# A change to a kernel

A Trainium2 kernel in raw Bass. Each change is traced through the code before it is run; then its result is given, and at the end why.

## The inputs

The reference program's inputs, by name, type and shape:

~~~text
x: float32 [128, 128, 128]
adj: float32 [128, 128, 128]
L0_gnn_W_q: float32 [128, 128]
L0_gnn_W_k: float32 [128, 128]
L0_gnn_W_v: float32 [128, 128]
L0_gnn_W_e: float32 [8, 1]
L0_gnn_W_o: float32 [128, 128]
L1_gnn_w_se: float32 [3, 128]
L1_gnn_b_se: float32 [3]
L1_gnn_conv1_w: float32 [128, 128, 1]
L1_gnn_bn1_g: float32 [128]
L1_gnn_bn1_b: float32 [128]
L1_gnn_bn1_m: float32 [128]
L1_gnn_bn1_v: float32 [128]
L1_gnn_conv2_w: float32 [128, 128, 17]
L1_gnn_bn2_g: float32 [128]
L1_gnn_bn2_b: float32 [128]
L1_gnn_bn2_m: float32 [128]
L1_gnn_bn2_v: float32 [128]
L1_gnn_w_msg: float32 [128, 128]
L1_gnn_b_msg: float32 [128]
L1_gnn_w_ih: float32 [384, 256]
L1_gnn_b_ih: float32 [384]
L1_gnn_w_hh: float32 [384, 128]
L1_gnn_b_hh: float32 [384]
L2_gnn_W_w: float32 [128, 128]
L2_gnn_W_b: float32 [128]
L2_gnn_a_w: float32 [256]
L2_gnn_a_b: float32 [1]
L3_gnn_W: float32 [128, 128]
L3_gnn_a: float32 [4, 64]
~~~

## The kernel

This version passes the check below. Parts that the changes do not touch are left out, as marked.

~~~python
from contextlib import ExitStack
import concourse.bass as bass
from concourse import mybir
F32 = mybir.dt.float32
BF16 = mybir.dt.bfloat16
ALU = mybir.AluOpType
ACT = mybir.ActivationFunctionType
AX = mybir.AxisListType.X
N = 128
GB = 4
W = GB * N
GROUPS = N // GB
H0, D0 = 8, 16
H3, D3 = 4, 32
TAPS, PAD = 17, 8
Q = N // 4
QP = Q + PAD // 2
EPS = 1e-5
NEG0 = -1.0e30
NEG3 = -9.0e15
SLOPE = 0.2
NS = 3
KS = 3 * NS
HC = N + 2
GC = N + H3
DMA = 16
(C_G1, C_B1, C_M1, C_V1, C_G2, C_B2, C_M2, C_V2, C_BIR, C_BIZ, C_BIN, C_BHR, C_BHZ, C_BHN, C_A1, C_A2,
 C_WB) = range(17)
NCOL = 17
R_WE, R_BM, R_WB, R_AB = 0, H0, H0 + N, H0 + 2 * N
NROW = H0 + 2 * N + 1
WQ, WK, WV, WO, W1, WM, WL2, WL2N, WL3, WL3T, WHH = (N * i for i in range(11))
WIC, WIN, WC2 = N * 13, N * 16, N * 19
NMAT = N * (19 + TAPS)
def build(nc, x_n, x_t, adj_n, adj_t, mats, wse, cols, rows, bse, att3, out):
    with ExitStack() as ctx:
        def sb(name, shape, dt=F32):
            return ctx.enter_context(nc.sbuf_tensor(name, shape, dt))
        def ps(name, shape, dt=F32):
            return ctx.enter_context(nc.psum_tensor(name, shape, dt))
        def sem(name):
            return ctx.enter_context(nc.semaphore(name))
        wm = sb("wm", [128, NMAT])
# ... lines 44 to 63 left out
        l3w = sb("l3w", [128, GC])
# ... lines 65 to 70 left out
        xt = [sb(f"xt{p}", [128, W]) for p in range(2)]
# ... lines 72 to 127 left out
        x3 = [sb(f"x3{p}", [128, W]) for p in range(2)]
        x3T = sb("x3T", [128, W])
        h3 = sb("h3", [128, GB, GC])
        z3 = sb("z3", [128, 2, W])
        l3 = sb("l3", [128, 2, W])
        nm3 = sb("nm3", [128, 2, GB])
        e3 = sb("e3", [128, 2, W])
        sum3 = sb("sum3", [128, 2, GB])
        rec3 = sb("rec3", [128, 2, GB])
        p3 = sb("p3", [128, 2, W])
        pT3 = sb("pT3", [128, 2, W])
        o3T = sb("o3T", [128, W])
# ... lines 140 to 145 left out
        S = [ps("S0", [128, W]), ps("S1", [128, W])]
        T = ps("T", [128, W])
        O = ps("O", [128, W])
        M = ps("M", [128, 2, W])
        L = ps("L", [128, 2, W])
# ... lines 151 to 169 left out
        def g(t, b):
            return t[:, b * N:(b + 1) * N]
        def per(t):
            return t.rearrange("p (b n) -> p b n", b=GB)
        def phases(t):
            return t.rearrange("p (b c r) -> p c b r", b=GB, c=4)
        def wide(s):
            return s.unsqueeze(2).broadcast_to([128, GB, N])
        def wait(eng, s, value):
            if isinstance(value, int) and value <= 0:
                return
            eng.wait_ge(s, value)
        def phases_of(t):
            return [not isinstance(t, int) or 0 <= t - d < GROUPS for d in (0, 1, 2, 3, 4, -1)]
        def steps(eng, step):
            for t in range(6):
                step(t // 2, t % 2, phases_of(t))
            with eng.Fori(3, GROUPS // 2 - 1) as k:
                step(k, 0, [True] * 6)
                step(k, 1, [True] * 6)
            for t in range(GROUPS - 2, GROUPS + 4):
                step(t // 2, t % 2, phases_of(t))
        block = ctx.enter_context(nc.Block())
        @block.sync
        def _(sp):
            def load(t, p):
                for dst, src in ((xt, x_t), (an, adj_n), (xn, x_n)):
                    sp.dma_start(dst[p][:, :], src[:, bass.ds(t * W, W)]).then_inc(loaded[p], DMA)
            def load_t(t, p):
                sp.dma_start(at[p][:, :], adj_t[:, bass.ds(t * W, W)]).then_inc(loaded_t[p], DMA)
            def load_t_next(t, p):
                sp.wait_ge(q["num_ps"], t - 1)
                load_t(t, p)
            def load_next(t, p):
                sp.wait_ge(q["v_ps"], t + 1)
                sp.wait_ge(q["res0_done"], t + 1)
                sp.wait_ge(q["mask3_ready"], t + 1)
                load(t + 2, p)
            def store(t, p):
                sp.wait_ge(ln_out[3], t + 1)
                sp.dma_start(out[:, bass.ds(t * W, W)], xo[p][:, :]).then_inc(stored[p], DMA)
            sp.dma_start(wm[:, 0:WIC], mats[:, 0:WIC]).then_inc(q["wload"], DMA)
            load(0, 0)
            sp.dma_start(col[:, :], cols).then_inc(q["wcol"], DMA)
# ... lines 214 to 217 left out
            for h in range(H3):
                for j in range(2):
                    sp.dma_start(att[h * D3:(h + 1) * D3, j * H3 + h:j * H3 + h + 1],
                                 att3[h, j * D3:(j + 1) * D3].rearrange("(d o) -> d o", o=1))\
                        .then_inc(q["wcol"], DMA)
            sp.dma_start(wm[:, WIC:NMAT], mats[:, WIC:NMAT]).then_inc(q["wload"], DMA)
            load(1, 1)
            load_t(0, 0)
# ... lines 226 to 240 left out
            for t in range(GROUPS - 3, GROUPS):
                store(t, t % 2)
            sp.wait_ge(stored[0], DMA * GROUPS // 2)
            sp.wait_ge(stored[1], DMA * GROUPS // 2)
        @block.gpsimd
        def _(pool):
# ... lines 247 to 277 left out
            def rsqrt(i, u):
                pool.wait_ge(ln_aggr[i], u + 1)
                pool.tensor_tensor(veps[i][:, :], meanv[i][:, :, 1], eps4[:, :], ALU.add)\
                    .then_inc(ln_veps[i], 1)
                pool.wait_ge(ln_veps[i], u + 1)
                pool.tensor_tensor(rstd[i][:, :], veps[i][:, :], neghalf[:, :], ALU.pow)\
                    .then_inc(ln_rstd[i], 1)
            def k_heads(s):
                wait(pool, q["qk_ps"], 8 * s)
                pool.wait_ge(q["kT_ready"], s + 1)
                pool.tensor_tensor(kh[:, 0, :], kT[:, :], headm[:, 0:1].broadcast_to([128, W]), ALU.mult)\
                    .then_inc(q["kh_ready"], 1)
            def k_heads_rest(s, heads):
                for h in heads:
                    pool.tensor_scalar(kh[:, h, :], kT[:, :], headm[:, h:h + 1], 1.0, ALU.mult, ALU.mult)\
                        .then_inc(q["kh_ready"], 1)
            def step(k, p, phases_now):
                l0, l1, l2, l3, l3e, ahead = phases_now
                t = 2 * k + p
                m, u = t - 1, t - 2
                if l3e:
                    rsqrt(3, t - 4)
                if l1:
                    pool.wait_ge(q["hp_ready"], m + 1)
                    wait(pool, q["c2_ps"], m)
                    e, o = xs[:, 6:8], xs[:, 4:6]
                    tt = pool.tensor_tensor
                    tt(xs[:, 0:2].rearrange("p y b i -> p (y b i)"), e.rearrange("p y b i -> p (y b i)"),
                       o.rearrange("p y b i -> p (y b i)"), ALU.subtract)
                    tt(xs[:, 2], e[:, 1], o[:, 0], ALU.subtract)
                    tt(xs[:, 3, :, 0:QP - 1], e[:, 0, :, 1:QP], o[:, 1, :, 0:QP - 1], ALU.subtract)\
                        .then_inc(q["x1_ready"], 1)
                    pool.wait_ge(q["x1_ready"], m + 1)
                    x2l = xs[:, 0:6].rearrange("p (k y) b i -> p k y b i", y=2)
                    tt(xd[:, :, :, :], x2l[:, :, 0], x2l[:, :, 1], ALU.subtract)
                    tt(xf[:, :, :, 0:QP - 1], x2l[:, :, 0, :, 1:QP], x2l[:, :, 1, :, 0:QP - 1], ALU.subtract)\
                        .then_inc(q["x2_ready"], 1)
                if l2:
                    rsqrt(2, u)
                if l1:
                    pool.wait_ge(loaded_t[1 - p], (k + p) * DMA)
                    pool.wait_ge(q["em_ready"], m + 1)
                    wait(pool, q["nmp_ps"], m)
                    pool.tensor_tensor(aT[:, :], em[:, :], at[1 - p][:, :], ALU.mult).then_inc(q["aT_done"], 1)
                if l1:
                    pool.wait_ge(q["n_ready"], m + 1)
                    wait(pool, q["y_done"], m)
                    pool.tensor_tensor(dx[:, :], x1T[:, :], nT[:, :], ALU.subtract)
                    pool.tensor_tensor(nx[:, :], x1T[:, :], nT[:, :], ALU.add).then_inc(q["dx_done"], 1)
                if l0:
                    rsqrt(0, t)
                if ahead:
                    k_heads(t + 1)
                    k_heads_rest(t + 1, range(1, 4))
                if l1:
                    rsqrt(1, m)
                if ahead:
                    k_heads_rest(t + 1, range(4, H0))
            k_heads(0)
            k_heads_rest(0, range(1, H0))
            steps(pool, step)
        @block.tensor
        def _(pe):
            mm = nc.tensor.matmul
            pe.wait_ge(q["ones_set"], 1)
            pe.wait_ge(q["wcol"], 12 * DMA)
            pe.wait_ge(q["wload"], 2 * DMA)
            mm(M[:, 0, 0:NROW - 1], ones[0:1, :], row[:, 0:NROW - 1], start=True, stop=True)\
                .then_inc(q["rows_ps"], 1)
            mm(M[0:1, 1, 0:2], col[:, C_WB:C_WB + 1], col[:, C_A1:C_A2 + 1], start=True, stop=True)\
                .then_inc(q["brow_ps"], 1)
            mm(L[:, 0, 0:2], wm[:, WL2N:WL2N + N], col[:, C_A1:C_A2 + 1], start=True, stop=True)
            mm(S[0][:, 0:2 * H3], wm[:, WL3T:WL3T + N], att[:, :], start=True, stop=True).then_inc(q["wa_ps"], 1)
            pe.wait_ge(q["brow_set"], 1)
            mm(S[1][:, 0:2], ones[0:1, :], brow[:, :], start=True, stop=True).then_inc(q["bl2_ps"], 1)
            pe.wait_ge(q["prep"], 1)
            def transpose4(dst, src):
                for b in range(GB):
                    last = nc.tensor.transpose(g(dst, b), g(src, b), ident[:, :])
                return last
            def project(s, p, k):
                pe.wait_ge(loaded[p], (k + 1) * 3 * DMA)
                wait(pe, q["sc_ready"], 8 * s)
                wait(pe, q["pT3_ready"], H3 * (s - 3))
                mm(S[0][:, :], wm[:, WQ:WQ + N], xt[p][:, :], start=True, stop=True).then_inc(q["q_ps"], 1)
                mm(S[1][:, :], wm[:, WK:WK + N], xt[p][:, :], start=True, stop=True).then_inc(q["k_ps"], 1)
            def project_v(s, p):
                wait(pe, q["res0_done"], s)
                for b in range(GB):
                    last = mm(g(T, b), g(xt[p], b), wm[:, WV:WV + N], start=True, stop=True)
                last.then_inc(q["v_ps"], 1)
            def scores(s, h):
                if h == 0:
                    pe.wait_ge(q["mask0_ready"], s + 1)
                    pe.wait_ge(q["qT_ready"], s + 1)
                pe.wait_ge(q["kh_ready"], 8 * s + h + 1)
                wait(pe, q["sc_ready"], 8 * s + h - 1)
                mm(S[h % 2][:, :], identb[:, :], mask0[:, :], start=True, stop=False, skip_group_check=True)
                for b in range(GB):
                    last = mm(g(S[h % 2], b), g(qT, b), g(kh[:, h, :], b), start=False, stop=True,
                              skip_group_check=True)
                last.then_inc(q["qk_ps"], 1)
            def probs_T(s, h):
                pe.wait_ge(q["p_ready"], 8 * s + h + 1)
                wait(pe, q["pT_ready"], 8 * s + h)
                if h == 0:
                    pe.wait_ge(q["v_ready"], s + 1)
                transpose4(T, p0[:, h % 2, :]).then_inc(q["tr_ps"], 1)
            def values(s, h):
                pe.wait_ge(q["pT_ready"], 8 * s + h + 1)
                if h == 0:
                    wait(pe, q["oT_ready"], s)
                r = slice(32 * (h // 2), 32 * (h // 2) + 32)
                for b in range(GB):
                    c = (b * H0 + h) * 32
                    last = mm(O[r, b * N:(b + 1) * N], vpad[:, c:c + 32], g(pT0[:, h % 2, :], b),
                              start=(h % 2 == 0 and b == 0), stop=(h % 2 == 1), skip_group_check=True)
                last.then_inc(q["pv_ps"], 1)
            def project_out(s):
                pe.wait_ge(q["oT_ready"], s + 1)
                for b in range(GB):
                    last = mm(g(T, b), g(oT, b), wm[:, WO:WO + N], start=True, stop=True)
                last.then_inc(q["wo_ps"], 1)
            def tap(t):
                return wm[:, WC2 + t * N:WC2 + (t + 1) * N]
            def products(slot, src, weights, start=False):
                for c, w in enumerate(weights):
                    last = mm(phases(M[:, 1, :])[:, slot], w,
                              src[:, :, c:c + Q], start=(start and c == 0), stop=True, skip_group_check=True)
                return last
            def conv(m, i):
# ... lines 409 to 427 left out
            def gate(bank, j, parts, done, first=True):
                for n, (w, src) in enumerate(parts):
                    last = mm(M[:, bank, :], wm[:, w + j * N:w + (j + 1) * N], src[:, :],
                              start=(first and n == 0), stop=(done is not None and n == len(parts) - 1))
                if done is not None:
                    last.then_inc(q[done], 1)
            def layer1(m, i):
                if i == 0:
                    pe.wait_ge(ln_out[0], m + 1)
                    wait(pe, q["g2_done"], m)
                    transpose4(M[:, 0, :], x1).then_inc(q["x1t_ps"], 1)
                if i == 1:
                    pe.wait_ge(q["x1T_ready"], m + 1)
                    wait(pe, ln_out[1], m)
                    mm(M[:, 1, :], wm[:, W1:W1 + N], x1T[:, :], start=True, stop=True).then_inc(q["c1_ps"], 1)
                    mm(M[0:KS, 0, :], wse_s[:, :], x1T[:, :], start=True, stop=True).then_inc(q["d_ps"], 1)
                if i == 2:
                    pe.wait_ge(q["dd_ready"], m + 1)
                    for b in range(GB):
                        last = mm(g(M[:, 0, :], b), g(x1T, b), wm[:, WM:WM + N], start=True, stop=True)
                    last.then_inc(q["msg_ps"], 1)
                if i == 3:
                    pe.wait_ge(q["lr_done"], m + 1)
                    pe.wait_ge(q["m1_done"], m + 1)
                    for b in range(GB):
                        last = mm(g(M[:, 0, :], b), g(ll, b), g(lr, b), start=True, stop=True)
                    last.then_inc(q["arg_ps"], 1)
                conv(m, i)
                if i == 6:
                    pe.wait_ge(q["aT_done"], m + 1)
                    pe.wait_ge(q["msg_ready"], m + 1)
                    for b in range(GB):
                        last = mm(g(M[:, 0, :], b), g(msg, b), g(aT, b), start=True, stop=True)
                    last.then_inc(q["nmp_ps"], 1)
                if i == 7:
                    pe.wait_ge(q["nmT_ready"], m + 1)
                    gate(0, 0, [(WHH, x1T), (WIN, nmT)], None)
                if i == 8:
                    pe.wait_ge(q["xc_ready"], m + 1)
                    gate(0, 0, [(WIC, xcT)], "r_ps", first=False)
                    gate(1, 1, [(WHH, x1T), (WIN, nmT), (WIC, xcT)], "z_ps")
                if i == 9:
                    pe.wait_ge(q["tr_ready"], m + 1)
                    gate(0, 2, [(WHH, x1T)], "ghn_ps")
                    pe.wait_ge(q["tz_ready"], m + 1)
                    gate(1, 2, [(WIC, xcT), (WIN, nmT)], "gin_ps")
                if i == 12:
                    pe.wait_ge(q["y_done"], m + 1)
                    transpose4(M[:, 1, :], yT).then_inc(q["yt_ps"], 1)
            def layer2(u, i, p):
                if i == 0:
                    pe.wait_ge(ln_out[1], u + 1)
                    wait(pe, q["r3_done"], u - 1)
                    transpose4(L[:, 0, :], x2).then_inc(q["x2t_ps"], 1)
                if i == 1:
                    pe.wait_ge(q["x2T_ready"], u + 1)
                    for b in range(GB):
                        c = (b % 2) * HC
                        last = mm(L[:, b // 2, c:c + HC], g(x2T, b), l2w[:, :], start=True, stop=True)
                    last.then_inc(q["h2_ps"], 1)
                if i == 3:
                    pe.wait_ge(q["hg_done"], u + 1)
                    for b in range(GB):
                        c = (b % 2) * HC
                        last = mm(L[:, b // 2, c:c + HC], g(at[p], b), hg[:, b, :], start=True, stop=True)
                    last.then_inc(q["num_ps"], 1)
            def layer3(t, u, i, p, l0, l2):
                if i == 4:
                    pe.wait_ge(ln_out[2], u + 1)
                    if l2:
                        pe.wait_ge(q["r2_done"], u + 2)
                    else:
                        pe.wait_ge(q["r3_done"], u)
                    transpose4(L[:, 0, :], x3[p]).then_inc(q["x3t_ps"], 1)
                if i == 5:
                    pe.wait_ge(q["x3T_ready"], u + 1)
                    for b in range(GB):
                        c = (b % 2) * GC
                        last = mm(L[:, b // 2, c:c + GC], g(x3T, b), l3w[:, :], start=True, stop=True)
                    last.then_inc(q["h3_ps"], 1)
                if 6 <= i < 6 + H3:
                    h = i - 6
                    if h == 0:
                        pe.wait_ge(q["h3_ready"], u + 1)
                        pe.wait_ge(q["mask3_kept"], u + 1)
                    else:
                        pe.wait_ge(q["z3_ready"], H3 * u + h)
                    mm(L[:, 0, :], wa2b[:, h, :], x3T[:, :], start=True, stop=False)
                    mm(L[:, 0, :], identb[:, :], mask3_late[:, :], start=False, stop=True)\
                        .then_inc(q["e3_ps"], 1)
                if 8 <= i < 8 + H3:
                    h = i - 8
                    pe.wait_ge(q["p3_ready"], H3 * u + h + 1)
                    if l0 and h == 0:
                        pe.wait_ge(q["sc_ready"], H0 * t + H0)
                    if h >= 2:
                        pe.wait_ge(q["pT3_ready"], H3 * u + h - 1)
                    transpose4(S[h % 2], p3[:, h % 2, :]).then_inc(q["tr3_ps"], 1)
                if 9 <= i < 9 + H3:
                    h = i - 9
                    pe.wait_ge(q["pT3_ready"], H3 * u + h + 1)
                    for b in range(GB):
                        last = mm(L[32 * h:32 * h + 32, 1, b * N:(b + 1) * N], h3[:, b, h * D3:(h + 1) * D3],
                                  g(pT3[:, h % 2, :], b), start=(b == 0), stop=True, skip_group_check=True)
                    last.then_inc(q["pv3_ps"], 1)
            def layer3_out(u):
                pe.wait_ge(q["o3T_ready"], u + 1)
                pe.wait_ge(q["z3_ready"], H3 * u + H3)
                transpose4(L[:, 0, :], o3T).then_inc(q["o3n_ps"], 1)
            def step(k, p, phases_now):
                l0, l1, l2, l3, l3e, ahead = phases_now
                t = 2 * k + p
                for i in range(SLOTS):
                    if l0:
                        if 0 <= i < H0:
                            scores(t, i)
                        if 0 <= i - 2 < H0:
                            probs_T(t, i - 2)
                    if l1:
                        layer1(t - 1, i)
                    if l0:
                        if 0 <= i - 3 < H0:
                            values(t, i - 3)
                        if i == H0 + 3:
                            project_out(t)
                    if l2:
                        layer2(t - 2, i, p)
                    if l3:
                        layer3(t, t - 3, i, 1 - p, l0, l2)
                        if i == SLOTS - 1:
                            layer3_out(t - 3)
                    if ahead:
                        if i == SLOTS - 2:
                            project(t + 1, 1 - p, k + p)
                        if i == SLOTS - 1:
                            project_v(t + 1, 1 - p)
            project(0, 0, 0)
            project_v(0, 0)
            steps(pe, step)
        @block.scalar
        def _(act):
            fn = nc.scalar.activation
            def project(s):
                act.wait_ge(q["q_ps"], s + 1)
                wait(act, q["qk_ps"], 8 * s)
                fn(qT[:, :], S[0][:, :], ACT.Copy, scale=float(D0) ** -0.5).then_inc(q["qT_ready"], 1)
                act.wait_ge(q["k_ps"], s + 1)
                wait(act, q["kh_ready"], 8 * s)
                fn(kT[:, :], S[1][:, :], ACT.Copy).then_inc(q["kT_ready"], 1)
            def project_v(s):
                act.wait_ge(q["v_ps"], s + 1)
                wait(act, q["pv_ps"], 8 * s)
                src = T[:, :].rearrange("p (m e d) -> p m e d", e=2, d=D0)
                dst = vpad[:, :].rearrange("p (m e f d) -> p m e f d", e=2, f=2, d=D0)
                fn(dst[:, :, 0, 0, :], src[:, :, 0, :], ACT.Copy)
                fn(dst[:, :, 1, 1, :], src[:, :, 1, :], ACT.Copy).then_inc(q["v_ready"], 1)
            def exps(s, h):
                act.wait_ge(q["nm_ready"], 8 * s + h + 1)
                wait(act, q["p_ready"], 8 * s + h - 1)
                for b in range(GB):
                    last = fn(g(e0[:, h % 2, :], b), g(sc0[:, h % 2, :], b), ACT.Exp, bias=nm0[:, h % 2, b:b + 1],
                              accum_out=sum0[:, h % 2, b:b + 1])
                last.then_inc(q["exp_done"], 1)
            def probs_T(s, h):
                act.wait_ge(q["tr_ps"], 8 * s + h + 1)
                wait(act, q["pv_ps"], 8 * s + h - 1)
                fn(pT0[:, h % 2, :], T[:, :], ACT.Copy).then_inc(q["pT_ready"], 1)
            def layer1(m, i):
                if i == 0:
                    act.wait_ge(q["x1t_ps"], m + 1)
                    wait(act, q["y_done"], m)
                    fn(x1T[:, :], M[:, 0, :], ACT.Copy).then_inc(q["x1T_ready"], 1)
                if i == 1:
                    act.wait_ge(q["c1_ps"], m + 1)
                    wait(act, q["c2_ps"], m)
                    fn(xs[:, 4:8, :, PAD // 4:PAD // 4 + Q],
                       phases(M[:, 1, :]), ACT.Relu, bias=bnb[:, 0:1], scale=bns[:, 0:1])\
                        .then_inc(q["hp_ready"], 1)
                    act.wait_ge(q["d_ps"], m + 1)
                    wait(act, q["lr_done"], m)
                    fn(dd[:, :], M[0:KS, 0, :], ACT.Identity, bias=bse_s[:, :]).then_inc(q["dd_ready"], 1)
                if i == 2:
                    act.wait_ge(q["dd_ready"], m + 1)
                    fn(sql[:, :], dd[:, :], ACT.Square, scale=sel[:, 2:3], bias=sel[:, 1:2])
                    fn(sqr[:, :], dd[:, :], ACT.Square, scale=sel[:, 1:2], bias=sel[:, 2:3])\
                        .then_inc(q["sq_ready"], 1)
                    act.wait_ge(q["m1_done"], m + 1)
                    wait(act, q["nmp_ps"], m)
                    fn(msg[:, :], m1[:, :], ACT.Relu).then_inc(q["msg_ready"], 1)
                if i == 3:
                    act.wait_ge(q["arg_ps"], m + 1)
                    wait(act, q["aT_done"], m)
                    fn(em[:, :], M[:, 0, :], ACT.Exp).then_inc(q["em_ready"], 1)
                if i == 6:
                    act.wait_ge(q["nmp_ps"], m + 1)
                    wait(act, q["gin_ps"], m)
                    fn(nmT[:, :], M[:, 0, :], ACT.Copy).then_inc(q["nmT_ready"], 1)
                if i == 7:
                    act.wait_ge(q["u_done"], m + 1)
                    fn(xcT[:, :], u1[:, :], ACT.Relu, bias=bnb[:, 1:2]).then_inc(q["xc_ready"], 1)
                if i == 8:
                    act.wait_ge(q["r_ps"], m + 1)
                    wait(act, q["rr_done"], m)
                    fn(tr[:, :], M[:, 0, :], ACT.Tanh, bias=gb[:, 0:1], scale=0.5).then_inc(q["tr_ready"], 1)
                    act.wait_ge(q["z_ps"], m + 1)
                    wait(act, q["zd_done"], m)
                    fn(tz[:, :], M[:, 1, :], ACT.Tanh, bias=gb[:, 1:2], scale=0.5).then_inc(q["tz_ready"], 1)
                if i == 10:
                    act.wait_ge(q["g2_done"], m + 1)
                    wait(act, q["dx_done"], m)
                    fn(nT[:, :], g2[:, :], ACT.Tanh, bias=col[:, C_BIN:C_BIN + 1]).then_inc(q["n_ready"], 1)
            def layer2(u, i):
                if i == 0:
                    act.wait_ge(q["x2t_ps"], u + 1)
                    wait(act, q["h2_ps"], u)
                    fn(x2T[:, :], L[:, 0, :], ACT.Copy).then_inc(q["x2T_ready"], 1)
                if i == 1:
                    act.wait_ge(q["hb_done"], u + 1)
                    wait(act, q["wr_done"], u)
                    fn(eg[:, :, :], h2[:, :, N:HC], ACT.Exp).then_inc(q["eg_ready"], 1)
            def layer3(u, i):
                if i == 4:
                    act.wait_ge(q["x3t_ps"], u + 1)
                    wait(act, q["e3_ps"], H3 * u)
                    fn(x3T[:, :], L[:, 0, :], ACT.Copy).then_inc(q["x3T_ready"], 1)
                if i == 5:
                    act.wait_ge(q["h3_ps"], u + 1)
                    wait(act, q["pv3_ps"], H3 * u)
                    fn(h3[:, :, :].rearrange("p (a b) c -> p a (b c)", a=2), L[:, 0:2, 0:2 * GC], ACT.Copy)\
                        .then_inc(q["h3_ready"], 1)
                if 8 <= i < 8 + H3:
                    h = i - 8
                    act.wait_ge(q["tr3_ps"], H3 * u + h + 1)
                    wait(act, q["pv3_ps"], H3 * u + h - 1)
                    fn(pT3[:, h % 2, :], S[h % 2][:, :], ACT.Copy).then_inc(q["pT3_ready"], 1)
                if 6 <= i < 6 + H3:
                    h = i - 6
                    if h == 0:
                        act.wait_ge(q["h3_ready"], u + 1)
                    act.wait_ge(q["e3_ps"], H3 * u + h + 1)
                    wait(act, q["l3_done"], H3 * u + h - 1)
                    for b in range(GB):
                        last = fn(g(z3[:, h % 2, :], b), g(L[:, 0, :], b), ACT.Identity,
                                  bias=h3[:, b, N + h:N + h + 1])
                    last.then_inc(q["z3_ready"], 1)
                if 7 <= i < 7 + H3:
                    h = i - 7
                    act.wait_ge(q["nm3_ready"], H3 * u + h + 1)
                    wait(act, q["p3_ready"], H3 * u + h - 1)
                    for b in range(GB):
                        last = fn(g(e3[:, h % 2, :], b), g(l3[:, h % 2, :], b), ACT.Exp,
                                  bias=nm3[:, h % 2, b:b + 1], accum_out=sum3[:, h % 2, b:b + 1])
                    last.then_inc(q["exp3_done"], 1)
            act.wait_ge(q["prep"], 1)
            def step(k, p, phases_now):
                l0, l1, l2, l3, l3e, ahead = phases_now
                t = 2 * k + p
                for i in range(SLOTS):
                    if l0:
                        if 0 <= i - 1 < H0:
                            exps(t, i - 1)
                        if 0 <= i - 2 < H0:
                            probs_T(t, i - 2)
                        if i == H0 + 3:
                            act.wait_ge(q["pv_ps"], 8 * t + 8)
                            wait(act, q["wo_ps"], t)
                            fn(oT[:, :], O[:, :], ACT.Copy).then_inc(q["oT_ready"], 1)
                    if l1:
                        layer1(t - 1, i)
                    if l2:
                        layer2(t - 2, i)
                    if l3:
                        layer3(t - 3, i)
                        if i == SLOTS - 2:
                            act.wait_ge(q["pv3_ps"], H3 * (t - 3) + H3)
                            wait(act, q["o3n_ps"], t - 3)
                            fn(o3T[:, :], L[:, 1, :], ACT.Copy).then_inc(q["o3T_ready"], 1)
                    if ahead:
                        if i == SLOTS - 2:
                            project(t + 1)
                        if i == SLOTS - 1:
                            project_v(t + 1)
            project(0)
# ... lines 711 to 713 left out
        def _(dve):
# ... lines 715 to 754 left out
            def layer_norm(i, u, src):
                for b in range(GB):
                    last = v.bn_stats(stats[i][:, b, :], g(src, b))
                last.then_inc(ln_stats[i], 1)
                dve.wait_ge(q["prep"], 1)
                dve.wait_ge(ln_stats[i], u + 1)
                for b in range(GB):
                    last = v.bn_aggr(meanv[i][:, b, :], stats[i][:, b, :])
                last.then_inc(ln_aggr[i], 1)
            def layer_norm_end(i, u, src, dst):
                dve.wait_ge(ln_rstd[i], u + 1)
                dve.wait_ge(ln_aggr[i], u + 1)
                for b in range(GB):
                    last = v.tensor_scalar(g(dst, b), g(src, b), meanv[i][:, b, 0:1], rstd[i][:, b:b + 1],
                                           ALU.subtract, ALU.mult)
                last.then_inc(ln_out[i], 1)
            def masks(s, p, k):
                dve.wait_ge(loaded[p], (k + 1) * 3 * DMA)
                wait(dve, q["qk_ps"], 8 * s)
                v.tensor_scalar(mask0[:, :], an[p][:, :], 0.0, NEG0, ALU.is_equal, ALU.mult)\
                    .then_inc(q["mask0_ready"], 1)
            def masks3(s, p):
                wait(dve, q["mask3_kept"], s - 1)
                v.tensor_scalar(mask3[p][:, :], an[p][:, :], 0.0, NEG3, ALU.is_le, ALU.mult)\
                    .then_inc(q["mask3_ready"], 1)
            def keep_mask3(u, p):
                dve.wait_ge(q["mask3_ready"], u + 1)
                wait(dve, q["e3_ps"], H3 * u)
                v.tensor_copy(mask3_late[:, :], mask3[p][:, :]).then_inc(q["mask3_kept"], 1)
            def scores(s, h, p):
                dve.wait_ge(q["qk_ps"], 8 * s + h + 1)
                wait(dve, q["exp_done"], 8 * s + h - 1)
                v.scalar_tensor_tensor(out=sc0[:, h % 2, :], in0=an[p][:, :], scalar=we[:, h:h + 1],
                                       in1=S[h % 2][:, :], op0=ALU.mult, op1=ALU.add).then_inc(q["sc_ready"], 1)
                dve.wait_ge(q["sc_ready"], 8 * s + h + 1)
                v.tensor_reduce(nm0[:, h % 2, :], per(sc0[:, h % 2, :]), AX, ALU.max, negate=True)\
                    .then_inc(q["nm_ready"], 1)
            def norm(s, h):
                dve.wait_ge(q["exp_done"], 8 * s + h + 1)
                v.reciprocal(rec0[:, h % 2, :], sum0[:, h % 2, :]).then_inc(q["rec_done"], 1)
                dve.wait_ge(q["rec_done"], 8 * s + h + 1)
                wait(dve, q["tr_ps"], 8 * s + h - 1)
                v.tensor_tensor(per(p0[:, h % 2, :]), per(e0[:, h % 2, :]), wide(rec0[:, h % 2, :]), ALU.mult)\
                    .then_inc(q["p_ready"], 1)
            def front_end(s, p):
                dve.wait_ge(q["wo_ps"], s + 1)
                wait(dve, ln_out[0], s)
                v.tensor_tensor(r0[:, :], T[:, :], xn[p][:, :], ALU.add).then_inc(q["res0_done"], 1)
                dve.wait_ge(q["res0_done"], s + 1)
                layer_norm(0, s, r0)
            def layer1(m, i):
# ... lines 806 to 862 left out
                    layer_norm(1, m, M[:, 1, :])
                if i == 13:
                    wait(dve, q["x2t_ps"], m)
                    wait(dve, q["r2_done"], m)
                    layer_norm_end(1, m, M[:, 1, :], x2)
            def layer2(u, i, p):
                if i == 1:
                    dve.wait_ge(q["h2_ps"], u + 1)
                    wait(dve, q["hg_done"], u)
                    for a in range(2):
                        last = v.tensor_tensor(h2[:, 2 * a:2 * a + 2, :],
                                               L[:, a, 0:2 * HC].rearrange("p (b c) -> p b c", c=HC),
                                               bl2.unsqueeze(1).broadcast_to([128, 2, HC]), ALU.add)
                    last.then_inc(q["hb_done"], 1)
                if i == 2:
                    dve.wait_ge(q["hb_done"], u + 1)
                    dve.wait_ge(q["eg_ready"], u + 1)
                    wait(dve, q["num_ps"], u)
                    v.tensor_tensor(hg[:, :, 0:N], h2[:, :, 0:N], wide(eg[:, :, 1]), ALU.mult)
                    v.tensor_copy(hg[:, :, N:HC], eg[:, :, 1:2].broadcast_to([128, GB, 2])).then_inc(q["hg_done"], 1)
                if i == 3:
                    num = L[:, 0:2, 0:2 * HC].rearrange("p a (b c) -> p a b c", c=HC)
                    dve.wait_ge(q["num_ps"], u + 1)
                    v.tensor_tensor(dn[:, :].rearrange("p (a b) -> p a b", a=2), num[:, :, :, N],
                                    eg[:, :, 0].rearrange("p (a b) -> p a b", a=2), ALU.mult)\
                        .then_inc(q["dn_done"], 1)
                    dve.wait_ge(q["dn_done"], u + 1)
                    v.reciprocal(rdn[:, :], dn[:, :]).then_inc(q["rdn_done"], 1)
                    dve.wait_ge(q["rdn_done"], u + 1)
                    v.tensor_tensor(wr[:, :], rdn[:, :], eg[:, :, 0], ALU.mult).then_inc(q["wr_done"], 1)
                    dve.wait_ge(q["wr_done"], u + 1)
                    dve.wait_ge(ln_out[1], u + 1)
                    wait(dve, ln_out[2], u)
                    for b in range(GB):
                        last = v.scalar_tensor_tensor(out=g(r2, b), in0=num[:, b // 2, b % 2, 0:N],
                                                      scalar=wr[:, b:b + 1], in1=g(x2, b),
                                                      op0=ALU.mult, op1=ALU.add)
                    last.then_inc(q["r2_done"], 1)
                    dve.wait_ge(q["r2_done"], u + 1)
                    layer_norm(2, u, r2)
                if i == 4:
                    wait(dve, q["x3t_ps"], u - 1)
                    wait(dve, q["r3_done"], u - 1)
                    layer_norm_end(2, u, r2, x3[p])
            def layer3(u, i):
                if 7 <= i < 7 + H3:
                    h = i - 7
                    dve.wait_ge(q["exp3_done"], H3 * u + h + 1)
                    v.reciprocal(rec3[:, h % 2, :], sum3[:, h % 2, :]).then_inc(q["rec3_done"], 1)
                    dve.wait_ge(q["rec3_done"], H3 * u + h + 1)
                    wait(dve, q["tr3_ps"], H3 * u + h - 1)
                    v.tensor_tensor(per(p3[:, h % 2, :]), per(e3[:, h % 2, :]), wide(rec3[:, h % 2, :]),
                                    ALU.mult).then_inc(q["p3_ready"], 1)
                if 6 <= i < 6 + H3:
                    h = i - 6
                    dve.wait_ge(q["z3_ready"], H3 * u + h + 1)
                    wait(dve, q["exp3_done"], H3 * u + h - 1)
                    v.scalar_tensor_tensor(out=l3[:, h % 2, :], in0=z3[:, h % 2, :], scalar=SLOPE,
                                           in1=z3[:, h % 2, :], op0=ALU.mult, op1=ALU.max)\
                        .then_inc(q["l3_done"], 1)
                    dve.wait_ge(q["l3_done"], H3 * u + h + 1)
                    v.tensor_reduce(nm3[:, h % 2, :], per(l3[:, h % 2, :]), AX, ALU.max, negate=True)\
                        .then_inc(q["nm3_ready"], 1)
            def layer3_end(u, p, k):
                dve.wait_ge(q["o3n_ps"], u + 1)
                dve.wait_ge(ln_out[2], u + 1)
                wait(dve, ln_out[3], u)
                v.tensor_tensor(r3[:, :], L[:, 0, :], x3[p][:, :], ALU.add).then_inc(q["r3_done"], 1)
                dve.wait_ge(q["r3_done"], u + 1)
                layer_norm(3, u, r3)
            def step(k, p, phases_now):
                l0, l1, l2, l3, l3e, ahead = phases_now
                t = 2 * k + p
                for i in range(SLOTS):
                    if l0:
                        if 0 <= i < H0:
                            scores(t, i, p)
                        if 0 <= i - 1 < H0:
                            norm(t, i - 1)
                    if l3e:
                        if i == 0:
                            layer3_end(t - 4, p, k)
                        if i == 1:
                            wait(dve, stored[p], (k - 2) * DMA)
                            layer_norm_end(3, t - 4, r3, xo[p])
                    if l1:
                        layer1(t - 1, i)
                    if l2:
                        layer2(t - 2, i, p)
                    if l3:
                        layer3(t - 3, i)
                    if ahead and i == H0 + 2:
                        masks(t + 1, 1 - p, k + p)
                    if l0:
                        if i == H0 + 3:
                            front_end(t, p)
                        if i == H0 + 4:
                            wait(dve, q["x1t_ps"], t)
                            layer_norm_end(0, t, r0, x1)
                            masks3(t, p)
                    if l2 and i == H0 + 3:
                        keep_mask3(t - 2, p)
            masks(0, 0, 0)
            steps(dve, step)
SLOTS = 14
def kernel(**inputs):
# ... lines 969 to 998 left out
    args = [nc.dram_tensor(f"in_{n}", a.shape, F32, kind="ExternalInput").ap() for n, a in arrays.items()]
    out = nc.dram_tensor("out_x", (N, N * N), F32, kind="ExternalOutput").ap()
# ... lines 1001 to 1004 left out
~~~

## The check

Each version is built for the chip and then run in the instruction-level simulator with its race detector on. The run must end, and the outputs must be finite and agree with the reference within bounds. A version can fail by a data race, a semaphore race, a deadlock, NaN or inf, wrong values, a read of memory that it has not written, or a refusal by the build. The simulator fills memory that was never written with NaN and refuses most reads of bytes that still belong to an earlier tile. The race detector takes semaphore waits and drains, with what follows from them, as order. Queue order serves between TensorE's matmuls and transposes, except in the row-tile case below; on another engine it does not order a compute instruction's write after an earlier compute instruction's read, whatever the distance. It also counts as data races, when nothing orders them, two engines on one PSUM bank and 32-partition quadrant, reads included; two matmuls from different row tiles of one tiling mode into one bank and quadrant; and two Pool instructions in which different Q7 cores both read or both write the same 16 partitions, the cores being counted from each operand's start partition. A wait on an engine's compute instruction covers its earlier compute instructions. Most reads of SBUF or PSUM bytes last written under another tensor's name are refused, padding included.

## Change 1, to the kernel above

~~~diff
--- before.py
+++ after.py
@@ -328,11 +328,11 @@
                     rsqrt(0, t)
                 if ahead:
                     k_heads(t + 1)
-                    k_heads_rest(t + 1, range(1, 4))
+                    k_heads_rest(t + 1, range(1, 2))
                 if l1:
                     rsqrt(1, m)
                 if ahead:
-                    k_heads_rest(t + 1, range(4, H0))
+                    k_heads_rest(t + 1, range(2, H0))
             k_heads(0)
             k_heads_rest(0, range(1, H0))
             steps(pool, step)
@@ -358,8 +358,9 @@
             def project(s, p, k):
                 pe.wait_ge(loaded[p], (k + 1) * 3 * DMA)
                 wait(pe, q["sc_ready"], 8 * s)
+                wait(pe, q["pT3_ready"], H3 * (s - 3) - 1)
+                mm(S[0][:, :], wm[:, WQ:WQ + N], xt[p][:, :], start=True, stop=True).then_inc(q["q_ps"], 1)
                 wait(pe, q["pT3_ready"], H3 * (s - 3))
-                mm(S[0][:, :], wm[:, WQ:WQ + N], xt[p][:, :], start=True, stop=True).then_inc(q["q_ps"], 1)
                 mm(S[1][:, :], wm[:, WK:WK + N], xt[p][:, :], start=True, stop=True).then_inc(q["k_ps"], 1)
             def project_v(s, p):
                 wait(pe, q["res0_done"], s)
@@ -382,11 +383,13 @@
                 wait(pe, q["pT_ready"], 8 * s + h)
                 if h == 0:
                     pe.wait_ge(q["v_ready"], s + 1)
+                    wait(pe, q["h3_ready"], s - 2)
                 transpose4(T, p0[:, h % 2, :]).then_inc(q["tr_ps"], 1)
             def values(s, h):
                 pe.wait_ge(q["pT_ready"], 8 * s + h + 1)
                 if h == 0:
                     wait(pe, q["oT_ready"], s)
+                    wait(pe, q["h3_ready"], s - 2)
                 r = slice(32 * (h // 2), 32 * (h // 2) + 32)
                 for b in range(GB):
                     c = (b * H0 + h) * 32
@@ -475,46 +478,50 @@
                     pe.wait_ge(q["y_done"], m + 1)
                     transpose4(M[:, 1, :], yT).then_inc(q["yt_ps"], 1)
             def layer2(u, i, p):
-                if i == 0:
+                if i == 1:
                     pe.wait_ge(ln_out[1], u + 1)
                     wait(pe, q["r3_done"], u - 1)
                     transpose4(L[:, 0, :], x2).then_inc(q["x2t_ps"], 1)
-                if i == 1:
+                if i == 2:
                     pe.wait_ge(q["x2T_ready"], u + 1)
                     for b in range(GB):
                         c = (b % 2) * HC
                         last = mm(L[:, b // 2, c:c + HC], g(x2T, b), l2w[:, :], start=True, stop=True)
                     last.then_inc(q["h2_ps"], 1)
-                if i == 3:
+                if i == 4:
                     pe.wait_ge(q["hg_done"], u + 1)
                     for b in range(GB):
                         c = (b % 2) * HC
                         last = mm(L[:, b // 2, c:c + HC], g(at[p], b), hg[:, b, :], start=True, stop=True)
                     last.then_inc(q["num_ps"], 1)
             def layer3(t, u, i, p, l0, l2):
-                if i == 4:
+                if i == 0:
                     pe.wait_ge(ln_out[2], u + 1)
-                    if l2:
-                        pe.wait_ge(q["r2_done"], u + 2)
-                    else:
-                        pe.wait_ge(q["r3_done"], u)
-                    transpose4(L[:, 0, :], x3[p]).then_inc(q["x3t_ps"], 1)
-                if i == 5:
+                    if l0:
+                        pe.wait_ge(q["v_ready"], t + 1)
+                    transpose4(T, x3[p]).then_inc(q["x3t_ps"], 1)
+                if i == 1:
                     pe.wait_ge(q["x3T_ready"], u + 1)
+                    wait(pe, q["oT_ready"], min(t, GROUPS) if isinstance(t, int) else t)
                     for b in range(GB):
-                        c = (b % 2) * GC
-                        last = mm(L[:, b // 2, c:c + GC], g(x3T, b), l3w[:, :], start=True, stop=True)
+                        dst = O[:, b * GC:(b + 1) * GC] if b < GB - 1 else T[:, 0:GC]
+                        last = mm(dst, g(x3T, b), l3w[:, :], start=True, stop=True)
                     last.then_inc(q["h3_ps"], 1)
-                if 6 <= i < 6 + H3:
-                    h = i - 6
+                if 5 <= i < 5 + H3:
+                    h = i - 5
                     if h == 0:
                         pe.wait_ge(q["h3_ready"], u + 1)
+                        if l2:
+                            pe.wait_ge(q["r2_done"], u + 2)
+                        else:
+                            pe.wait_ge(q["r3_done"], u)
                         pe.wait_ge(q["mask3_kept"], u + 1)
                     else:
                         pe.wait_ge(q["z3_ready"], H3 * u + h)
                     mm(L[:, 0, :], wa2b[:, h, :], x3T[:, :], start=True, stop=False)
                     mm(L[:, 0, :], identb[:, :], mask3_late[:, :], start=False, stop=True)\
                         .then_inc(q["e3_ps"], 1)
+            def layer3_T(t, u, i, l0):
                 if 8 <= i < 8 + H3:
                     h = i - 8
                     pe.wait_ge(q["p3_ready"], H3 * u + h + 1)
@@ -541,26 +548,27 @@
                     if l0:
                         if 0 <= i < H0:
                             scores(t, i)
-                        if 0 <= i - 2 < H0:
-                            probs_T(t, i - 2)
+                        if 0 <= i - 3 < H0:
+                            values(t, i - 3)
+                    if l3:
+                        layer3(t, t - 3, i, 1 - p, l0, l2)
                     if l1:
                         layer1(t - 1, i)
-                    if l0:
-                        if 0 <= i - 3 < H0:
-                            values(t, i - 3)
-                        if i == H0 + 3:
-                            project_out(t)
                     if l2:
                         layer2(t - 2, i, p)
+                    if l0 and 0 <= i - 2 < H0:
+                        probs_T(t, i - 2)
+                    if l0 and i == H0 + 3:
+                        project_out(t)
                     if l3:
-                        layer3(t, t - 3, i, 1 - p, l0, l2)
-                        if i == SLOTS - 1:
-                            layer3_out(t - 3)
+                        layer3_T(t, t - 3, i, l0)
                     if ahead:
                         if i == SLOTS - 2:
                             project(t + 1, 1 - p, k + p)
                         if i == SLOTS - 1:
                             project_v(t + 1, 1 - p)
+                    if l3 and i == SLOTS - 1:
+                        layer3_out(t - 3)
             project(0, 0, 0)
             project_v(0, 0)
             steps(pe, step)
@@ -637,31 +645,34 @@
                     wait(act, q["dx_done"], m)
                     fn(nT[:, :], g2[:, :], ACT.Tanh, bias=col[:, C_BIN:C_BIN + 1]).then_inc(q["n_ready"], 1)
             def layer2(u, i):
-                if i == 0:
+                if i == 1:
                     act.wait_ge(q["x2t_ps"], u + 1)
                     wait(act, q["h2_ps"], u)
                     fn(x2T[:, :], L[:, 0, :], ACT.Copy).then_inc(q["x2T_ready"], 1)
-                if i == 1:
+                if i == 2:
                     act.wait_ge(q["hb_done"], u + 1)
                     wait(act, q["wr_done"], u)
                     fn(eg[:, :, :], h2[:, :, N:HC], ACT.Exp).then_inc(q["eg_ready"], 1)
             def layer3(u, i):
-                if i == 4:
+                if i == 0:
                     act.wait_ge(q["x3t_ps"], u + 1)
                     wait(act, q["e3_ps"], H3 * u)
-                    fn(x3T[:, :], L[:, 0, :], ACT.Copy).then_inc(q["x3T_ready"], 1)
-                if i == 5:
+                    fn(x3T[:, :], T[:, :], ACT.Copy).then_inc(q["x3T_ready"], 1)
+                if i == 1:
                     act.wait_ge(q["h3_ps"], u + 1)
                     wait(act, q["pv3_ps"], H3 * u)
-                    fn(h3[:, :, :].rearrange("p (a b) c -> p a (b c)", a=2), L[:, 0:2, 0:2 * GC], ACT.Copy)\
-                        .then_inc(q["h3_ready"], 1)
-                if 8 <= i < 8 + H3:
-                    h = i - 8
-                    act.wait_ge(q["tr3_ps"], H3 * u + h + 1)
-                    wait(act, q["pv3_ps"], H3 * u + h - 1)
-                    fn(pT3[:, h % 2, :], S[h % 2][:, :], ACT.Copy).then_inc(q["pT3_ready"], 1)
+                    fn(h3[:, 0:GB - 1, :].rearrange("p b c -> p (b c)"), O[:, 0:(GB - 1) * GC], ACT.Copy)
+                    fn(h3[:, GB - 1, :], T[:, 0:GC], ACT.Copy).then_inc(q["h3_ready"], 1)
                 if 6 <= i < 6 + H3:
                     h = i - 6
+                    act.wait_ge(q["nm3_ready"], H3 * u + h + 1)
+                    wait(act, q["p3_ready"], H3 * u + h - 1)
+                    for b in range(GB):
+                        last = fn(g(e3[:, h % 2, :], b), g(l3[:, h % 2, :], b), ACT.Exp,
+                                  bias=nm3[:, h % 2, b:b + 1], accum_out=sum3[:, h % 2, b:b + 1])
+                    last.then_inc(q["exp3_done"], 1)
+                if 5 <= i < 5 + H3:
+                    h = i - 5
                     if h == 0:
                         act.wait_ge(q["h3_ready"], u + 1)
                     act.wait_ge(q["e3_ps"], H3 * u + h + 1)
@@ -670,14 +681,11 @@
                         last = fn(g(z3[:, h % 2, :], b), g(L[:, 0, :], b), ACT.Identity,
                                   bias=h3[:, b, N + h:N + h + 1])
                     last.then_inc(q["z3_ready"], 1)
-                if 7 <= i < 7 + H3:
-                    h = i - 7
-                    act.wait_ge(q["nm3_ready"], H3 * u + h + 1)
-                    wait(act, q["p3_ready"], H3 * u + h - 1)
-                    for b in range(GB):
-                        last = fn(g(e3[:, h % 2, :], b), g(l3[:, h % 2, :], b), ACT.Exp,
-                                  bias=nm3[:, h % 2, b:b + 1], accum_out=sum3[:, h % 2, b:b + 1])
-                    last.then_inc(q["exp3_done"], 1)
+                if 8 <= i < 8 + H3:
+                    h = i - 8
+                    act.wait_ge(q["tr3_ps"], H3 * u + h + 1)
+                    wait(act, q["pv3_ps"], H3 * u + h - 1)
+                    fn(pT3[:, h % 2, :], S[h % 2][:, :], ACT.Copy).then_inc(q["pT3_ready"], 1)
             act.wait_ge(q["prep"], 1)
             def step(k, p, phases_now):
                 l0, l1, l2, l3, l3e, ahead = phases_now
@@ -686,22 +694,22 @@
                     if l0:
                         if 0 <= i - 1 < H0:
                             exps(t, i - 1)
-                        if 0 <= i - 2 < H0:
-                            probs_T(t, i - 2)
                         if i == H0 + 3:
                             act.wait_ge(q["pv_ps"], 8 * t + 8)
                             wait(act, q["wo_ps"], t)
                             fn(oT[:, :], O[:, :], ACT.Copy).then_inc(q["oT_ready"], 1)
+                    if l3:
+                        layer3(t - 3, i)
                     if l1:
                         layer1(t - 1, i)
                     if l2:
                         layer2(t - 2, i)
-                    if l3:
-                        layer3(t - 3, i)
-                        if i == SLOTS - 2:
-                            act.wait_ge(q["pv3_ps"], H3 * (t - 3) + H3)
-                            wait(act, q["o3n_ps"], t - 3)
-                            fn(o3T[:, :], L[:, 1, :], ACT.Copy).then_inc(q["o3T_ready"], 1)
+                    if l0 and 0 <= i - 2 < H0:
+                        probs_T(t, i - 2)
+                    if l3 and i == SLOTS - 1:
+                        act.wait_ge(q["pv3_ps"], H3 * (t - 3) + H3)
+                        wait(act, q["o3n_ps"], t - 3)
+                        fn(o3T[:, :], L[:, 1, :], ACT.Copy).then_inc(q["o3T_ready"], 1)
                     if ahead:
                         if i == SLOTS - 2:
                             project(t + 1)
@@ -866,7 +874,7 @@
                     wait(dve, q["r2_done"], m)
                     layer_norm_end(1, m, M[:, 1, :], x2)
             def layer2(u, i, p):
-                if i == 1:
+                if i == 2:
                     dve.wait_ge(q["h2_ps"], u + 1)
                     wait(dve, q["hg_done"], u)
                     for a in range(2):
@@ -874,13 +882,13 @@
                                                L[:, a, 0:2 * HC].rearrange("p (b c) -> p b c", c=HC),
                                                bl2.unsqueeze(1).broadcast_to([128, 2, HC]), ALU.add)
                     last.then_inc(q["hb_done"], 1)
-                if i == 2:
+                if i == 3:
                     dve.wait_ge(q["hb_done"], u + 1)
                     dve.wait_ge(q["eg_ready"], u + 1)
                     wait(dve, q["num_ps"], u)
                     v.tensor_tensor(hg[:, :, 0:N], h2[:, :, 0:N], wide(eg[:, :, 1]), ALU.mult)
                     v.tensor_copy(hg[:, :, N:HC], eg[:, :, 1:2].broadcast_to([128, GB, 2])).then_inc(q["hg_done"], 1)
-                if i == 3:
+                if i == 4:
                     num = L[:, 0:2, 0:2 * HC].rearrange("p a (b c) -> p a b c", c=HC)
                     dve.wait_ge(q["num_ps"], u + 1)
                     v.tensor_tensor(dn[:, :].rearrange("p (a b) -> p a b", a=2), num[:, :, :, N],
@@ -900,7 +908,7 @@
                     last.then_inc(q["r2_done"], 1)
                     dve.wait_ge(q["r2_done"], u + 1)
                     layer_norm(2, u, r2)
-                if i == 4:
+                if i == 5:
                     wait(dve, q["x3t_ps"], u - 1)
                     wait(dve, q["r3_done"], u - 1)
                     layer_norm_end(2, u, r2, x3[p])
@@ -913,8 +921,8 @@
                     wait(dve, q["tr3_ps"], H3 * u + h - 1)
                     v.tensor_tensor(per(p3[:, h % 2, :]), per(e3[:, h % 2, :]), wide(rec3[:, h % 2, :]),
                                     ALU.mult).then_inc(q["p3_ready"], 1)
-                if 6 <= i < 6 + H3:
-                    h = i - 6
+                if 5 <= i < 5 + H3:
+                    h = i - 5
                     dve.wait_ge(q["z3_ready"], H3 * u + h + 1)
                     wait(dve, q["exp3_done"], H3 * u + h - 1)
                     v.scalar_tensor_tensor(out=l3[:, h % 2, :], in0=z3[:, h % 2, :], scalar=SLOPE,
@@ -934,11 +942,8 @@
                 l0, l1, l2, l3, l3e, ahead = phases_now
                 t = 2 * k + p
                 for i in range(SLOTS):
-                    if l0:
-                        if 0 <= i < H0:
-                            scores(t, i, p)
-                        if 0 <= i - 1 < H0:
-                            norm(t, i - 1)
+                    if l0 and 0 <= i < H0:
+                        scores(t, i, p)
                     if l3e:
                         if i == 0:
                             layer3_end(t - 4, p, k)
@@ -951,6 +956,8 @@
                         layer2(t - 2, i, p)
                     if l3:
                         layer3(t - 3, i)
+                    if l0 and 0 <= i - 1 < H0:
+                        norm(t, i - 1)
                     if ahead and i == H0 + 2:
                         masks(t + 1, 1 - p, k + p)
                     if l0:
~~~

### Trace

1. Hunks in order.
- Pool: `k_heads_rest` is split 1 / 2..7 instead of 1..3 / 4..7.
- PE `project`: Q waits for `pT3_ready` >= H3*(s-3)-1, K for the full count (banks S0, S1).
- PE `probs_T` and `values` at h=0 also wait for `h3_ready` >= s-2 (banks T, O).
- PE `layer2` moves from slots 0,1,3 to 1,2,4.
- PE `layer3`: the x3 transpose goes to T at slot 0, the h3 products go to O and T at slot 1, and the e3 slots become 5..8. The r2/r3 waits move to e3 h=0. `layer3_T` is split off.
- PE `step`: new order inside a slot, `layer3_out` last.
- ACT: the same slot moves; x3T is read from T, h3 from O and T; exp3 is placed before z3, pT3 last; o3T moves to slot 13.
- DVE: layer2 to slots 2..5, l3 to slots 5..8, `norm` after layer3.

2. Pool split. The `kh_ready` count still rises by 8 per group, heads in order. `rsqrt(1, m)` needs DVE's slot-12 statistics, which need no kh of t+1. No cycle arises, and the WAR wait `qk_ps` >= 8*s stays in front.

3. `project`. For s=4 (t=3, u=0), Q waits for 3 and K for 4. `pT3_ready` = 3 means that h=2, the last reader of S[0], is read out; 4 covers h=3 in S[1]. Both banks are covered.

4. Widths. GC=132, so O holds 3*132=396 columns and T holds 132, each inside 512. Each h3 product writes one bank. ACT reads fp32 PSUM and writes 396+132=528 = GB*GC elements of h3. The operands are legal. `values` then restarts each quadrant with `start` at h even, b=0, which clears the bits left by h3; the other columns overwrite.

5. T in a middle trip, t=10, u=7. `v_ready` >= 11 says that ACT has read V out of T. Its `project_v(10)` had waited for `res0_done` >= 10, so DVE's `front_end(9)` read is also behind it. `x3T_ready` >= 8 precedes the h3 write to T, and `probs_T(10,0)` waits for `h3_ready` >= 8. Ordered.

6. O at t=10: `oT_ready` >= 10 covers the copy of group 9, and `values` waits for `h3_ready` >= 8. At t=GROUPS and beyond the bound is min(t, 32)=32, which is reachable. At t=3 `wait(..., s - 2)` is 1, the first h3; at t=2 it is 0 and skipped, with no layer3 running.

7. L. The x2 transpose at slot 1 waits for `r3_done` >= u-1, so DVE's read of L[:,0] for u-2 is over. At t=3 `ln_out[1]` >= 2 covers DVE's r2 read at step 2. e3 h=0 at slot 5 waits for `r2_done` >= u+2, which DVE gives at slot 4; at t=34 `r3_done` >= 31 serves. pv3 into L[:,1] comes later than that wait. o3T is read before `layer3_out` passes, hence before the next h2 write.

8. Does the new order deadlock? PE slot 2 `probs_T(t,0)` needs ACT's h3 at slot 1 and DVE's norm at slot 1. PE slot 4 needs `hg_done` from DVE slot 3, which needs eg from ACT slot 2. PE slot 8 `layer3_T` needs p3 h=0 from DVE slot 7, exp3 from ACT slot 6 and nm3 from DVE slot 5. At slot 11 ACT does oT before pT3, as PE does `project_out` before tr3. PE slot 13 does `project_v` then `layer3_out`; ACT gives o3T before its own `project_v`. No printed cycle.

9. Layer3 double buffers. z3 h=2 waits for `l3_done` 4u+1, l3 h=2 for `exp3_done` 4u+1, and exp3 h=2 for `p3_ready` 4u+1, which covers e3 and sum3. x3T waits for `e3_ps` 4u, h3 for `pv3_ps` 4u. x3[p] is rewritten at DVE slot 5 after `r3_done` >= u-1. These hold.

10. T at the tail, t=GROUPS=32, u=29. Here l0 is false, so the `v_ready` wait is absent, and `layer3` at slot 0 runs ahead of `layer1`, whose `ln_out[0]` >= 32 would have covered group 31. The only wait before `transpose4(T, x3[p])` is `ln_out[2]` >= 30. DVE raises that in step 31 at slot 5. But `front_end(31)` reads T (`T[:, :], xn[p][:, :]`) in step 31 at slot 11, later in DVE's queue.

11. Does an earlier PE wait close it? In step 31 `ahead` is false (32 < 32 fails), so `project_v`, with its `res0_done` wait, is gone. PE slot 11 waits for `p3_ready` (DVE slot 10). Slot 13 waits for o3T and z3, ACT events that, apart from the `y_done` wait in slot 12, rest on no DVE event after slot 10. Slot 12 waits for `y_done` >= 31. Its DVE line lies in left-out layer1 code. Inside DVE slot 11, layer1 is called before `front_end`, so a y at slot 11 covers nothing of the T read; only a y at slot 12 would. The printed pattern puts DVE producers one slot before their PE consumer (`hg_done` slot 3 to PE slot 4), but this does not fix it.

12. The O hand-off has an explicit tail bound, the T hand-off has none. PE writing T while DVE may read it is an unordered WAR and a same-bank access of two engines, which the Trainium skill's page on PSUM counts as a collision.

13. Weighing. Steady state, ramp, counts and queue cycles close. The one open place is T at t=32, where no printed wait orders `front_end(31)` before the x3 transpose; only an unseen position of `y_done` could. The forecast is a data race on T, with real doubt because of that line.

Verdict before the run: it fails with a data race (chance of passing: 42 in 100).

### Result

The version failed with a data race.

~~~text
PsumBankConflict: PSUM bank conflict (core 0): PE WRITE(T) and the earlier DVE READ(T) both use PSUM bank 2, partitions 0-31, and nothing orders them: the earlier instruction is DVE instruction #3889 and engine PE is only synchronized with DVE instructions through #3888.
Prior Instruction I-8636 : DVE TensorTensor wait:S[ln_out0]>=31 out=[dt.float32@r0_set:[[512, 128], [1, 512]]] in=[dt.float32@T_set:[[512, 128], [1, 512]], dt.float32@xn1_set:[[512, 128], [1, 512]]] op=AluOpType.add  update:S[res0_done]++1
Current Instruction I-3900 :  PE Matmult wait:S[ln_out2]>=30 out=[dt.float32@T_set:[[512, 128], [1, 128]]] in=[dt.float32@ident_set:[[128, 128], [1, 128]], dt.float32@x31_set:[[512, 128], [1, 128]]] start_tensor_calc=True stop_tensor_calc=True is_transpose=True tile_size=(128, 128) tile_position=(0, 0) 
~~~

## Trying a fix

Step 10 found this fault. The DVE read of T and `xn1` that raises `res0_done` is `front_end(31)`; PE's `ln_out2` >= 30 guards the x3 transpose for u=29 at t=32. PE is synchronized only through DVE #3888, one short of #3889. The tail branch must await `res0_done` >= 32.

~~~diff
--- before.py
+++ after.py
@@ -500,4 +500,6 @@
                     if l0:
                         pe.wait_ge(q["v_ready"], t + 1)
+                    else:
+                        pe.wait_ge(q["res0_done"], GROUPS)
                     transpose4(T, x3[p]).then_inc(q["x3t_ps"], 1)
                 if i == 1:
~~~

`res0_done` reaches 32 with the very read named in the message, so T is free before the transpose. `front_end(31)` needs `wo_ps` >= 32, which PE gives at slot 11 of step 31, so no cycle arises; at t=33 and 34 the count already stands. T's later h3 hand-off follows `x3T_ready`, and O keeps its own tail bound. The remaining risk is a hidden fault in the last steps, which the stopped run had not reached. Chance of passing: 89 in 100.

The patched version passed the check.

The pass confirms that `res0_done` >= `GROUPS` orders the last DVE read of T before the tail transposes, and that no second fault shows in the steps the failing run had not reached; it was not run on a chip. The patch cures the fault. It gives up only the unsafe overlap of that transpose with `front_end(31)`.

## Why change 1 failed

The deciding rule comes from the check: two engines on one PSUM bank and quadrant need an order. The Trainium skill's page on PSUM agrees, and a chip would be exposed: an overlap raises `PSUM_COLLISION`, and an early write would replace what DVE still has to read. Whether the timing overlaps there is not run. Before the change the x3 transpose wrote `L[:, 0, :]`, and PE did not write T after `project_out(31)`.

The trace in hindsight. The forecast of a data race was right, and for the right cause: step 10 found the pair, and step 11 showed that the `project_v` wait is gone.

Step 5 is false in "Its `project_v(10)` had waited for `res0_done` >= 10" if that is read of ACT, the engine just named. ACT's `project_v` waits for `v_ps` and `pv_ps`; the `res0_done` wait is in PE's `project_v` and reaches ACT through `v_ps`. The conclusion holds.

Step 11 left `y_done` open because its DVE line is in left-out layer1 code. The message settles that doubt: neither `y_done` nor any other wait of PE covers the T read. The patched version leaves the steady state, the ramp and the O hand-off as the change made them, and its pass in the simulator agrees with the closures in steps 2 to 9.

To carry over. When a PSUM write is moved to a bank that another pipeline stage uses, check the drain steps in which that stage is switched off: a wait guarded by the stage's flag, or one in its skipped prefetch, no longer covers the bank's last reader.
